# A change to a kernel

A Trainium2 kernel in raw Bass. Each change is traced through the code before it is run; then its result is given, and at the end why.

## The inputs

From the reference program:

~~~python
kernel_name = 'mk_gnn_ffn_d2_gnn_r16_5cc8e7'
~~~

The reference program's inputs, by name, type and shape:

~~~text
x: float32 [6250, 256]
src: int32 [100000]
dst: int32 [100000]
edge_type_8: int32 [100000]
edge_weight: float32 [100000]
L0_gnn_W: float32 [256, 256]
L0_gnn_b: float32 [256]
L0_gnn_W1: float32 [256, 256]
L0_gnn_b1: float32 [256]
L0_gnn_W2: float32 [256, 256]
L0_gnn_b2: float32 [256]
L0_ffn_router_w: float32 [8, 256]
L0_ffn_w1: float32 [8, 256, 256]
L0_ffn_b1: float32 [8, 256]
L0_ffn_w2: float32 [8, 256, 256]
L0_ffn_b2: float32 [8, 256]
L1_gnn_weight: float32 [8, 256, 256]
L1_gnn_h_bias: float32 [256]
L1_gnn_loop_weight: float32 [256, 256]
L1_ffn_router_w1: float32 [256, 128]
L1_ffn_router_b1: float32 [128]
L1_ffn_router_w2: float32 [128, 6]
L1_ffn_router_b2: float32 [6]
L1_ffn_expert_w1: float32 [6, 256, 256]
L1_ffn_expert_b1: float32 [6, 256]
L1_ffn_expert_w2: float32 [6, 256, 256]
L1_ffn_expert_b2: float32 [6, 256]
L1_ffn_expert_w3: float32 [6, 256, 256]
L1_ffn_expert_b3: float32 [6, 256]
~~~

## The kernel

This version passes the check below. Parts that the changes do not touch are left out, as marked.

~~~python
import concourse.bass as bass
from concourse import mybir
from contextlib import ExitStack
f32 = mybir.dt.float32
bf16 = mybir.dt.bfloat16
i32 = mybir.dt.int32
u32 = mybir.dt.uint32
u8 = mybir.dt.uint8
ALU = mybir.AluOpType
ACT = mybir.ActivationFunctionType
AX = mybir.AxisListType.X
ds = bass.ds
N, D, E, P = 6250, 256, 100000, 128
B = -(-N // P)
NP = B * P
U = 6
UH = U // 2
UW = 18
UG = 6
UD = 8
UD_DVE, UD_ACT = range(0, 5), range(5, 8)
T = 800
TG = 7
ROW = 264
BK = B + 1
R0, REL = 8, 8
CAP = NP + P
NT0 = -(-2 * NP // P) + R0 - 1
NS0 = 3
AHEAD = 4
E1 = 6
CB = 7
CN = CB * P
HN = CN // 2
NC = B // CB
BIG = 1024
EPS = 1e-5
DST, SRC, DST_W = 0, 1, 2
PER_ROUND = (U, UW, UW)
HALVES = ((0, (B + 1) // 2), ((B + 1) // 2, B))
ROUNDS_AT, BEFORE_AT = 10, 18
C_IOTA, C_ID, C_TRI, C_ONE, C_ZERO = 0, 128, 256, 384, 512
C_NODE, C_NEG, C_BLK, C_I8, C_REV, C_NEXT, C_N = 768, 817, 867, 917, 925, 932, 939
K_B, K_B1, K_F0, K_R1, K_X1, K_X2, K_N = 0, 2, 4, 20, 21, 33, 45
SQH = 0.5 ** 0.5
def build(nc, x, src_t, dst_t, type_t, weight_t, dst_rows, consts, shifted, bias_cols,
# ... lines 47 to 49 left out
    with ctx:
        def sb(name, shape, dt=f32):
            return ctx.enter_context(nc.sbuf_tensor(name, shape, dt))
        def sem(name):
            return ctx.enter_context(nc.semaphore(name))
        def sems(name, n):
            return [sem(f"{name}{i}") for i in range(n)]
        msgs = nc.dram_tensor("msgs_sorted", [T * P, ROW], f32, kind="Internal").ap()
        hx = nc.dram_tensor("hx_rows", [NP * REL, D], f32, kind="Internal").ap()
        xd = nc.dram_tensor("routed_rows", [R0 * (CAP + P), D], f32, kind="Internal").ap()
        yd = nc.dram_tensor("expert_rows", [NT0 * P, D], f32, kind="Internal").ap()
        X = sb("X", [P, B, D])
# ... lines 62 to 64 left out
        C = sb("C", [P, C_N])
        GW = sb("GW", [P, 4 * 512])
        KC = sb("KC", [P, K_N])
# ... lines 68 to 80 left out
        iota, ident, tri = C[:, C_IOTA:C_IOTA + P], C[:, C_ID:C_ID + P], C[:, C_TRI:C_TRI + P]
        ones, zeros = C[:, C_ONE:C_ONE + P], C[:, C_ZERO:C_ZERO + D]
        XS = R1[:, :].rearrange("p (b d) -> p b d", d=D)
# ... lines 84 to 92 left out
        OHB = R2[:, 0:BK * T // 4].bitcast(u8).rearrange("p (b t) -> p b t", b=BK)
# ... lines 94 to 141 left out
        b2_rows = R2[:, 256:256 + R0 * D].rearrange("p (e d) -> p e d", e=R0)
        x_in0, x_turned0, hidden0, y_out0 = (
            R2[:, 2304 + NS0 * D * i:2304 + NS0 * D * (i + 1)].rearrange("p (s d) -> p s d", s=NS0) for i in range(4))
        w_now0 = R2[:, 5376:5376 + NS0 * 512].rearrange("p (s k o) -> p s k o", s=NS0, k=2)
        y_back0 = R2[:, 6912:6912 + CB * 2 * D].rearrange("p (s a d) -> p s a d", s=CB, a=2)
        idx_back0 = R2[:, 10496:10496 + 2 * CB].bitcast(u32).rearrange("p (s a) -> p s a", s=CB)
# ... lines 148 to 157 left out
        WR = R1[:, R0 * 1024:R0 * 1024 + 2 * REL * D].rearrange("p (k n) -> p k n", k=2)
# ... lines 159 to 176 left out
        HB = sb("HB", [P, D])
        RW = sb("RW", [P, 2, 8])
# ... lines 179 to 182 left out
        PS = ctx.enter_context(nc.psum_tensor("PS", [P, 8, 512], f32))
        PB = [PS[:, i, :] for i in range(8)]
# ... lines 185 to 189 left out
        def phase_end(e):
            k = phases[id(e)] = phases.get(id(e), 0) + 1
            e.drain().then_inc(phase_done, 1)
            e.wait_ge(phase_done, 5 * k)
        class Chain:
            def __init__(self, e, s):
                self.e, self.s, self.base, self.n = e, s, 0, 0
            def link(self, ins):
                ins.then_inc(self.s, 1)
                self.n += 1
                self.e.wait_ge(self.s, self.base + self.n)
            def pause(self):
                self.e.sem_inc(pauses, 1)
            def loop(self, i, per):
                self.start, self.per = self.base + self.n, per
                self.base, self.n = self.start + i * per, 0
            def loop_end(self, count):
                assert self.n == self.per, (self.n, self.per)
                self.base, self.n = self.start + count * self.per, 0
        pauses, loads_begun = sem("pauses"), sem("loads_begun")
        dve_step, pool_step = sem("dve_step"), sem("pool_step")
        def block_row(e, which, b):
            row = e.value_load(tab[0:1, ds(b + BK * which, 1)], min_val=0, max_val=2 ** 31 - 1)
            why = "the fields of a table's entry"
            return (nc.s_assert_within(e.snap(row & 1023), 0, T - 1, skip_runtime_bounds_check_because=why),
                    nc.s_assert_within(e.snap((row >> ROUNDS_AT) & 255), 1, T, skip_runtime_bounds_check_because=why),
                    nc.s_assert_within(e.snap(row >> BEFORE_AT), 0, B * T, skip_runtime_bounds_check_because=why))
        def rounds_before(e, which, b):
            if b == 0:
                return 0
            row = e.value_load(tab[0:1, BK * which + b:BK * which + b + 1], min_val=0, max_val=2 ** 31 - 1)
            return nc.s_assert_within(e.snap(row >> BEFORE_AT), b, B * T,
                                      skip_runtime_bounds_check_because="a round per block or more")
        def slot_idx(half, u):
            return idx[:, half * U + u:half * U + u + 1]
        def since(at, start):
            return at if isinstance(start, int) else (at - start) & ((1 << (31 - BEFORE_AT)) - 1)
        def this_round(e, which, lo, before, j, start=0):
            why = "rounds are cut so that a block's last one begins at its last tile or before"
            return (nc.s_assert_within(e.snap(lo + j * PER_ROUND[which]), 0, T - PER_ROUND[which],
                                       skip_runtime_bounds_check_because=why),
                    e.snap((before + j) * PER_ROUND[which]),
                    e.snap(since(before + j, start) * 16))
# ... lines 233 to 254 left out
            sem("logits_mm"), sem("max_made"), sem("probs_made"), sem("picked0_ready"), sem("ranks0"),
            sem("idx0_made"), sem("dispatched"))
        places_saved, tab0_made, tails_cleared, in_b2 = (
            sem("places_saved"), sem("tab0_made"), sem("tails_cleared"), sem("in_b2"))
        row0_in, row0_turned, row0_moved, w0_now, hid0f_mm, hid0f_moved, y0_mm, y0_moved, y0_sent = (
            sems("row0_in", NS0), sem("row0_turned"), sem("row0_moved"), sem("w0_now"), sem("hid0f_mm"),
            sem("hid0f_moved"), sem("y0_mm"), sem("y0_moved"), sems("y0_sent", NS0))
        idx0_copied, y0_added, scales_r = (
            sem("idx0_copied"), sem("y0_added"), sem("scales_r"))
        norm_made, turned, slot_moved = (
            sem("norm_made"), sem("turned"), sem("slot_moved"))
        hid1_mm, hid1_moved, y1_mm, y1_added = sem("hid1_mm"), sem("hid1_moved"), sem("y1_mm"), sem("y1_added")
        pair_mm, pair_act, pair_dve, loop_mm, loop_added = (
            sem("pair_mm"), sem("pair_act"), sem("pair_dve"), sem("loop_mm"), sem("loop_added"))
        hx_out, hx_freed = sem("hx_out"), sem("hx_freed")
        gidx_made, got, oh2_made, row2_used = sem("gidx_made"), sems("got", UW), sem("oh2_made"), sem("row2_used")
        agg_added, agg2_added = sem("agg_added"), sem("agg2_added")
        scales1, norm1_made = sem("scales1"), sem("norm1_made")
        rh_mm, rh_moved, tops_made, gates_made = (
            sem("rh_mm"), sem("rh_moved"), sem("tops_made"), sem("gates_made"))
        comb1_ready, comb1_t, comb1_moved, bias1_mm, bias1_added = (
            sem("comb1_ready"), sem("comb1_t"), sem("comb1_moved"), sem("bias1_mm"), sem("bias1_added"))
        out_done = sem("out_done")
        def y_bank(s):
            return PB[6 + s % 2][:, s // 2 * D:s // 2 * D + D]
        def wait_from_one(e, s, n):
            if not isinstance(n, int) or n > 0:
                e.wait_ge(s, n)
        def tiles0_loop(e, first, step, last):
            for i in range(first, NS0):
                step(i, i % NS0, i // NS0)
            with e.Fori(1, NT0 // NS0 - 1) as j:
                for s in range(NS0):
                    step(e.snap(j * NS0 + s), s, j)
            for i in range(NT0 - NS0, NT0 + last):
                step(i, i % NS0, i // NS0)
        def table0(e, which, i):
            at = tab0[0:1, which * P + i:which * P + i + 1] if isinstance(i, int) else tab0[0:1, ds(i + which * P, 1)]
            return e.value_load(at, min_val=0, max_val=(R0 - 1, R0 * (CAP + P) - P)[which])
        def turn_bank(s):
            return PB[s % 2][:, 0:D].rearrange("p (k n) -> p k n", k=2)
        HIDDEN1 = [(0, 0)] + [x for e in range(E1) for x in ([(0, e + 1)] if e + 1 < E1 else []) + [(1, e)]]
        PE_BIAS, PE_TURN, PE_HIDDEN, PE_LOGITS = 4, 5, 7, 8
        ACT_NORM, ACT_TURNED, ACT_HIDDEN, ACT_PROBS, ACT_GATES = 4, 6, 8, 10, 11
        dst_line = dst_rows.rearrange("(o t) e -> o (t e)", o=1)
        block = ctx.enter_context(nc.Block())
        @block.sync
        def _(sp):
            for to, of in ((C[:, :], consts), (blk_shift[:, :], shifted), (KC[:, :], bias_cols)):
# ... lines 304 to 361 left out
            def load_row(i, s, j):
                row = table0(sp, 1, i)
                wait_from_one(sp, row0_turned, i - 2)
                sp.dma_start(x_in0[:, s, :], xd[ds(row, P), :]).then_inc(row0_in[s], 16)
            tiles0_loop(sp, 0, load_row, 0)
            phase_end(sp)
# ... lines 368 to 387 left out
        def _(pool):
# ... lines 389 to 395 left out
            with pool.Fori(0, T // (2 * UD)) as i:
                for h in range(2):
                    at = pool.snap(i * (2 * UD) + h * UD)
                    pool.wait_ge(blk_made, i * 2 + h + 1)
                    for a in (1, 2):
                        ins = nc.gpsimd.tensor_tensor(wt_blk[:, h, :, a, :], blk_eq[:, h, :, :],
                                                      wt_part[a][:, ds(at, UD)].unsqueeze(2).broadcast_to([P, UD, B]),
                                                      ALU.mult)
                    ins.then_inc(low_made, 1)
            phase_end(pool)
            last_row = pool.to_reg(T * P - 1)
# ... lines 407 to 428 left out
            def scale0(b):
                pool.wait_ge(var_made, b + 1)
                nc.gpsimd.tensor_tensor(rstd0, var0, power0, ALU.pow).then_inc(rstd_made, 1)
            def save0(b):
                pool.wait_ge(norm0_made, b + 1)
                nc.gpsimd.tensor_tensor(X[:, ds(b, 1), :], X[:, ds(b, 1), :], x_norm0.unsqueeze(1),
                                        ALU.add)
                wait_from_one(pool, dispatched, b * 32)
                pool.sem_inc(sends_begun, 1)
                nc.gpsimd.tensor_copy(x_stage, x_norm0).then_inc(norm0_added, 1)
            def dispatch0(b):
                pool.wait_ge(norm0_added, b + 1)
                pool.wait_ge(idx0_made, b + 1)
                pool.sem_inc(sends_begun, 1)
                nc.gpsimd.tensor_copy(SPOT0[:, ds(b, 1), :], idx0.unsqueeze(1))
                nc.gpsimd.tensor_copy(PICK0[:, ds(b, 1), :],
                                      pick0.rearrange("p a e -> p (a e)").unsqueeze(1)).then_inc(places_saved, 1)
                for a in range(2):
                    pool.sem_inc(sends_begun, 1)
                    pool.indirect_dma_start(
                        xd, bass.IndirectOffsetOnAxis(ap=idx0[:, a:a + 1], axis=0), x_stage, None,
                        bounds_check=last_place, oob_is_err=False).then_inc(dispatched, 16)
# ... lines 451 to 463 left out
            def send_row(i, s, j):
                pool.wait_ge(y0_moved, i + 1)
                pool.dma_start(yd[ds(i * P, P), :], y_out0[:, s, :]).then_inc(y0_sent[s], 16)
            tiles0_loop(pool, 0, send_row, 0)
            for k in range(NS0):
                pool.wait_ge(y0_sent[k], NT0 // NS0 * 16)
            phase_end(pool)
            def fetch_back(b, s):
                wait_from_one(pool, y0_added, b - CB + 1)
                pool.sem_inc(gathers_begun, 1)
                nc.gpsimd.tensor_copy(idx_back0[:, s, :].unsqueeze(1),
                                      SPOT0[:, ds(b, 1), :]).then_inc(idx0_copied, 1)
                pool.wait_ge(idx0_copied, b + 1)
                pool.sem_inc(gathers_begun, 1)
                for a in range(2):
                    pool.indirect_dma_start(
                        y_back0[:, s, a, :], None, yd, bass.IndirectOffsetOnAxis(ap=idx_back0[:, s, a:a + 1], axis=0),
                        ).then_inc(got[s], 16)
            def scale_r(b):
                pool.wait_ge(var_made, b + (B + 1))
                nc.gpsimd.tensor_tensor(rstd[:, ds(b, 1)], var_r, power_r, ALU.pow).then_inc(rstd_made, 1)
# ... lines 485 to 513 left out
        def _(act):
# ... lines 515 to 520 left out
            with act.Fori(0, T // (2 * UD)) as i:
                for h in range(2):
                    act.wait_ge(now_made, i * 2 + h + 1)
                    for k, s in enumerate(UD_ACT):
                        ins = nc.scalar.activation(distance[:, h, k, :], iota, ACT.Abs, bias=minus_lo[:, h, s:s + 1])
                    ins.then_inc(dist_made, 1)
                    act.wait_ge(dist_made, i * 2 + h + 1)
                    for k, s in enumerate(UD_ACT):
                        ins = nc.scalar.activation(lo_eq[:, h, s, :], distance[:, h, k, :], ACT.Relu,
                                                   bias=ones[:, 0:1], scale=-1.0)
                    ins.then_inc(lo_made_act, 1)
            act.wait_ge(root_in, 1)
            nc.scalar.activation(sc1[:, :], sc1[:, :], ACT.Sqrt)
# ... lines 534 to 539 left out
            for half, (first_b, end_b) in enumerate(HALVES):
                start = rounds_before(act, DST, first_b)
                with act.Fori(first_b, end_b) as b:
                    lo, rounds, before = block_row(act, DST, b)
                    with act.Fori(0, rounds) as j:
                        t0, n, dmas = this_round(act, DST, lo, before, j, start)
                        for u in range(U):
                            act.wait_ge(scattered[half][u], dmas + 16)
                            nc.scalar.activation(msg[:, half, u, D:D + 1], srcf[:, ds(t0 + u, 1)], ACT.Copy)
                            act.wait_ge(exp_done, n + U + u + 1)
                            nc.scalar.activation(msg[:, half, u, 0:D], PB[u][:, 0:D], ACT.Copy,
                                                 scale=wts[:, ds(t0 + u, 1)]).then_inc(msg_made, 1)
            phase_end(act)
            def begin_sums(b):
                act.wait_ge(agg_turned, b + 1)
                nc.scalar.activation(agg_in, X[:, ds(b, 1), :], ACT.Identity, bias=nmr[:, ds(b, 1)],
                                     scale=rstd[:, ds(b, 1)]).then_inc(agg_begun, 1)
            def head_turned(b):
                act.wait_ge(agg_turned, b + 2)
                nc.scalar.activation(agg_t, PB[2][:, 0:D].rearrange("p (k n) -> p k n", k=2),
                                     ACT.Copy).then_inc(agg_t_made, 1)
            def head_layer(b, made, to, bank, func, k0, signal):
                act.wait_ge(made, b + 1)
                for m in range(2):
                    ins = nc.scalar.activation(to[:, m, :], PB[bank][:, m * P:(m + 1) * P], func,
                                               bias=KC[:, k0 + m:k0 + m + 1])
                ins.then_inc(signal, 1)
            def route_xt(b):
                act.wait_ge(x_turn_mm, b + 1)
                nc.scalar.activation(xt0, PB[4][:, 0:D].rearrange("p (k n) -> p k n", k=2),
                                     ACT.Copy).then_inc(x_turn_moved, 1)
            def route_probs(b):
                act.wait_ge(max_made, b + 1)
                nc.scalar.activation(prob0, PB[5][:, 0:8], ACT.Exp, bias=neg_max0,
                                     accum_out=prob_sum0).then_inc(probs_made, 1)
# ... lines 575 to 589 left out
            with act.Fori(0, B - 2) as i:
                step(act.snap(i + 2), act.snap(i + 1), i)
            step(None, B - 1, B - 2)
            step(None, None, B - 1)
            phase_end(act)
            def normalise():
                with act.Fori(0, NC) as c:
                    for s in range(CB):
                        act.wait_ge(scales_r, c * CB + s + 1)
                        act.wait_ge(slot_moved, c * CB + s + 1)
                        nc.scalar.activation(xn[:, s % 4, :], X[:, ds(c * CB + s, 1), :], ACT.Identity,
                                             bias=nmr[:, ds(c * CB + s, 1)],
                                             scale=rstd[:, ds(c * CB + s, 1)]).then_inc(norm_made, 1)
                        if s:
                            pairs(c, s - 1)
                    pairs(c, CB - 1)
            def pairs(c, s):
                act.wait_ge(hx_freed, c * CB + s + (2 if s == 0 else 1))
                for q in (0, 2):
                    act.wait_ge(pair_mm, c * (4 * CB) + 4 * s + q + 1)
                    nc.scalar.activation(hxs[:, s % 2, q * 512:(q + 1) * 512], PB[2 + q][:, :],
                                         ACT.Copy).then_inc(pair_act, 1)
            def move_row(i, s):
                act.wait_ge(row0_turned, i + 1)
                nc.scalar.activation(x_turned0[:, s, :], PB[s][:, 0:D], ACT.Copy).then_inc(row0_moved, 1)
            def hidden_row(i, s, j):
                if not isinstance(i, int) or i + 1 < NT0:
                    move_row(i + 1, (s + 1) % NS0)
                e = table0(act, 0, i)
                wait_from_one(act, y0_mm, i - 2)
                act.wait_ge(hid0f_mm, i + 1)
                for m in range(2):
                    ins = nc.scalar.activation(hidden0[:, s, m * P:(m + 1) * P], PB[3 + s][:, m * P:(m + 1) * P],
                                               ACT.Gelu, bias=KC[:, ds(e * 2 + (K_F0 + m), 1)])
                ins.then_inc(hid0f_moved, 1)
            move_row(0, 0)
            tiles0_loop(act, 0, hidden_row, 0)
            phase_end(act)
            normalise()
            phase_end(act)
            def norm1(b):
                act.wait_ge(scales1, b + 1)
                nc.scalar.activation(x_norm, X[:, ds(b, 1), :], ACT.Identity, bias=nmr1,
                                     scale=rstd1).then_inc(norm1_made, 1)
            def turned1_out(b):
                act.wait_ge(x_turn_mm, b + (B + 1))
                nc.scalar.activation(x_turned[:, ds(b % 2 * D, D)], PB[1][:, 0:D], ACT.Copy).then_inc(x_turn_moved, 1)
            def router_hidden(b):
                act.wait_ge(rh_mm, b + 1)
                nc.scalar.activation(router_h, PB[2][:, 0:P], ACT.Relu,
                                     bias=KC[:, K_R1:K_R1 + 1]).then_inc(rh_moved, 1)
            def probs(b):
                act.wait_ge(max_made, b + (B + 1))
                nc.scalar.activation(prob[:, 0:E1], PB[1][:, 0:E1], ACT.Exp, bias=neg_max,
                                     accum_out=prob_sum).then_inc(probs_made, 1)
            def gate_exps(b):
                act.wait_ge(tops_made, b + 1)
                nc.scalar.activation(gates, top1[:, 0:2], ACT.Exp, bias=neg_top,
                                     accum_out=gate_sum).then_inc(gates_made, 1)
            stages = {ACT_NORM: norm1, ACT_TURNED: turned1_out, ACT_HIDDEN: router_hidden, ACT_PROBS: probs,
                      ACT_GATES: gate_exps}
            def hidden1(before, b):
                for at, (layer, e) in enumerate(HIDDEN1):
                    for m in range(2):
                        k0 = (K_X1, K_X2)[layer] + 2 * e + m
                        i = 2 * at + m
                        act.wait_ge(hid1_mm, before * (4 * E1) + i + 1)
                        nc.scalar.activation((H1, H2)[layer][:, e % 2, m, :], PB[3 + i % 3][:, 0:P], ACT.Relu,
                                             bias=KC[:, k0:k0 + 1]).then_inc(hid1_moved, 1)
                    if b is not None and at in stages:
                        stages[at](b)
# ... lines 661 to 666 left out
        def _(dve):
# ... lines 668 to 689 left out
            with dve.Fori(0, T // (2 * UD)) as i:
                for h in range(2):
# ... lines 692 to 702 left out
                    for s in UD_DVE:
                        ins = nc.vector.tensor_scalar(lo_eq[:, h, s, :], iota, lo_now[:, s:s + 1], None,
                                                      ALU.is_equal)
                    ins.then_inc(lo_made, 1)
                    nc.vector.tensor_tensor(wt_blk[:, h, :, 0, :], blk_eq[:, h, :, :],
                                            wt_part[0][:, ds(at, UD)].unsqueeze(2).broadcast_to([P, UD, B]),
# ... lines 709 to 826 left out
            def one_hots0(b, n, dmas, k):
                dve.wait_ge(row_in[k], dmas + 16)
                for u in range(UG * k, UG * (k + 1)):
                    dve.wait_ge(row_used, n + u + 1)
                    nc.vector.tensor_scalar(oneh_w[:, u, :], iota, back[:, u, D:D + 1], C[:, ds(b + C_NEG, 1)],
                                            ALU.subtract, ALU.is_equal).then_inc(oh_made, 1)
            def add_sums0(b, rounds_before):
                dve.wait_ge(row_used, rounds_before * UW + 2 * UW)
                dve.wait_ge(agg_begun, b + 1)
                dve.wait_ge(agg_added, rounds_before + 1)
                nc.vector.scalar_tensor_tensor(
                    agg_in.unsqueeze(1), PS[:, ds(b % 2, 1), 0:D], dinv[:, ds(b, 1)], agg_in.unsqueeze(1),
                    ALU.mult, ALU.add).then_inc(agg_added, 1)
            def more_rounds0(b, rounds, before):
                with dve.If(rounds > 1):
                    with dve.Fori(1, rounds) as j:
                        add_sums0(b, before + j - 1)
                        for k in range(UW // UG):
                            one_hots0(b, dve.snap((before + j) * UW), dve.snap((before + j) * 16), k)
            def head_sum(b):
                dve.wait_ge(head_y, b + 1)
                nc.vector.tensor_tensor(X[:, ds(b, 1), :], X[:, ds(b, 1), :], PB[3][:, 0:D],
                                        ALU.add).then_inc(head_added, 1)
                dve.wait_ge(head_added, b + 2)
                ch.pause()
                ch.link(nc.vector.bn_stats(stat0, X[:, ds(b, 1), :]))
                ch.pause()
                ch.link(nc.vector.bn_aggr(mv0, stat0))
                nc.vector.tensor_scalar(var0, mv0[:, 1:2], EPS, None, ALU.add).then_inc(var_made, 1)
            def head_norm(b):
                dve.wait_ge(rstd_made, b + 1)
                dve.wait_ge(norm0_added, b)
                nc.vector.tensor_scalar(x_norm0.unsqueeze(1), X[:, ds(b, 1), :], mv0[:, 0:1], rstd0, ALU.subtract,
                                        ALU.mult).then_inc(norm0_made, 1)
            def route0_max(b):
                dve.wait_ge(logits_mm, b + 1)
                ch.link(nc.vector.tensor_reduce(neg_max0, PB[5][:, 0:8], AX, ALU.max))
                nc.vector.tensor_scalar(neg_max0, neg_max0, -1.0, None, ALU.mult).then_inc(max_made, 1)
# ... lines 865 to 882 left out
            def route0_places(b):
                dve.wait_ge(ranks0, b + 1)
                ch.link(nc.vector.tensor_tensor(place0, PB[5][:, 256:264], cum0, ALU.add))
                ch.link(nc.vector.tensor_tensor(spot0, pick0, place0.unsqueeze(1).broadcast_to([P, 2, R0]), ALU.mult))
                dve.wait_ge(norm0_added, b + 1)
                nc.vector.tensor_tensor(cum0, cum0, PB[5][:, 264:272], ALU.add)
                ch.link(nc.vector.tensor_reduce(place0[:, 0:2], spot0, AX, ALU.add))
                nc.vector.tensor_copy(idx0, place0[:, 0:2]).then_inc(idx0_made, 1)
            def tables0():
# ... lines 892 to 911 left out
                for a in range(2):
                    ins = nc.vector.tensor_copy(tab0[0:1, P * a:P * (a + 1)], PB[4][0:1, P * a:P * (a + 1)])
                ins.then_inc(tab0_made, 1)
            def step(b, head, route, last=False, row=None, next_b=None):
                loaded = None
                if b is not None:
                    lo, rounds, before = row or block_row(dve, SRC, b)
                    n, dmas = dve.snap(before * UW), dve.snap(before * 16)
                    one_hots0(b, n, dmas, 1)
# ... lines 921 to 938 left out
                if b is not None:
                    add_sums0(b, before + rounds - 1)
                    dve.wait_ge(agg_added, before + rounds + 1)
                    dve.sem_inc(agg_ready, 1)
                return loaded
            e8 = C[:, C_I8:C_I8 + 8]
            nc.vector.memset(power0, -0.5)
            nc.vector.tensor_scalar(cum0, e8, float(CAP), None, ALU.mult)
            one_hots0(0, 0, 0, 0)
            step(0, None, None)
            step(1, 0, None)
            with dve.Fori(0, (B - 3) // 2) as pair:
                ch.loop(pair, 26)
                i = dve.snap(pair * 2)
                row = step(dve.snap(i + 2), dve.snap(i + 1), i, next_b=dve.snap(i + 3))
                step(dve.snap(i + 3), dve.snap(i + 2), dve.snap(i + 1), row=row)
            ch.loop_end((B - 3) // 2)
            step(B - 1, B - 2, B - 3, last=True)
            step(None, B - 1, B - 2)
            step(None, None, B - 1)
            tables0()
            phase_end(dve)
            def weights_row(i, s):
                e = table0(dve, 0, i)
                wait_from_one(dve, hid0f_mm, i - 2)
                nc.vector.tensor_copy(w_now0[:, s, :, :].unsqueeze(1), W0[:, ds(e, 1), 0, :, :]).then_inc(w0_now, 1)
            def out_row(i, s, j):
                if not isinstance(i, int) or i + 1 < NT0:
                    weights_row(i + 1, (s + 1) % NS0)
                e = table0(dve, 0, i)
                wait_from_one(dve, y0_sent[s], j * 16)
                dve.wait_ge(y0_mm, i + 1)
                nc.vector.tensor_tensor(y_out0[:, s, :].unsqueeze(1), y_bank(s).unsqueeze(1), b2_rows[:, ds(e, 1), :],
                                        ALU.add).then_inc(y0_moved, 1)
            dve.wait_ge(in_b2, 16)
            dve.wait_ge(in_w0, 16 * 2 * R0)
            weights_row(0, 0)
            ch.link(nc.vector.tensor_tensor(moved_by0, PICK0.rearrange("p b (a e) -> p (b a) e", e=R0),
                                            move0.unsqueeze(1).broadcast_to([P, 2 * B, R0]), ALU.mult))
            ch.link(nc.vector.tensor_reduce(moves0, moved_by0, AX, ALU.add))
            ch.link(nc.vector.tensor_tensor(SPOT0.rearrange("p b a -> p (b a)"), moves0,
                                            SPOT0.rearrange("p b a -> p (b a)"), ALU.add))
            tiles0_loop(dve, 0, out_row, 0)
            phase_end(dve)
            nc.vector.memset(power_r, -0.5)
            dve.wait_ge(in_small, 112)
            def combine(b, s, c):
                dve.wait_ge(got[s], c * 32 + 32)
                for a in range(2):
                    ins = nc.vector.scalar_tensor_tensor(
                        X[:, ds(b, 1), :], y_back0[:, s, a, :].unsqueeze(1), GATE0[:, ds(b, 1), a:a + 1],
                        X[:, ds(b, 1), :], ALU.mult, ALU.add)
                    if a:
                        ins.then_inc(y0_added, 1)
                        dve.wait_ge(y0_added, b + 1)
                    else:
                        ch.link(ins)
                ch.pause()
                ch.link(nc.vector.bn_stats(stat_r, X[:, ds(b, 1), :]))
                dve.wait_ge(rstd_made, b + B)
                ch.pause()
                ch.link(nc.vector.bn_aggr(mv_r, stat_r))
                nc.vector.tensor_scalar(var_r, mv_r[:, 1:2], EPS, None, ALU.add).then_inc(var_made, 1)
            def scales_of(b):
                dve.wait_ge(rstd_made, b + (B + 1))
                nc.vector.scalar_tensor_tensor(nmr[:, ds(b, 1)], mv_r[:, 0:1], -1.0, rstd[:, ds(b, 1)], ALU.mult,
                                               ALU.mult).then_inc(scales_r, 1)
            def block_step(b, s, c, per):
                dve.wait_ge(turned, b + 1)
                nc.vector.tensor_copy(xts[:, s, :, :], turn_bank(s)).then_inc(slot_moved, 1)
                if not isinstance(b, int) or b + 2 < B:
                    n, at = (s + 2) % CB, c + (s + 2) // CB
                    combine(b + 2, n, at)
                    scales_of(b + 2)
                if not isinstance(b, int) or b > 0:
                    pairs(*((c, s - 1) if s else (c - 1, CB - 1)))
            def move_blocks():
# ... lines 1016 to 1028 left out
            def pairs(c, s):
                dve.wait_ge(hx_freed, c * CB + s + (2 if s == 0 else 1))
                for q in (1, 3):
                    dve.wait_ge(pair_mm, c * (4 * CB) + 4 * s + q + 1)
                    nc.vector.tensor_copy(hxs[:, s % 2, q * 512:(q + 1) * 512], PB[2 + q][:, :]).then_inc(pair_dve, 1)
                dve.wait_ge(loop_mm, c * CB + s + 1)
                ch.link(nc.vector.scalar_tensor_tensor(X[:, ds(c * CB + s, 1), :], PB[6 + s % 2][:, 0:D], SQH,
                                                       X[:, ds(c * CB + s, 1), :], ALU.mult, ALU.add))
                nc.vector.tensor_tensor(X[:, ds(c * CB + s, 1), :], X[:, ds(c * CB + s, 1), :], HB[:, :].unsqueeze(1),
                                        ALU.add).then_inc(loop_added, 1)
# ... lines 1039 to 1041 left out
            def one_hots(b, t0, n, us):
                for u in us:
                    dve.wait_ge(row2_used, n + u + 1)
                    nc.vector.tensor_scalar(oneh_l[:, u, :], iota, dstf[:, ds(t0 + u, 1)],
                                            C[:, ds(b + C_NEG, 1)], ALU.subtract,
                                            ALU.is_equal).then_inc(oh2_made, 1)
            def add_sums(b, before, n):
                dve.wait_ge(row2_used, n + 2 * UW)
                nc.vector.scalar_tensor_tensor(
                    X[:, ds(b, 1), :], PB[0][:, 0:D], SQH, X[:, ds(b, 1), :],
                    ALU.mult, ALU.add).then_inc(agg2_added, 1)
                dve.wait_ge(agg2_added, before + 2)
            class Edges:
                def __init__(self, b):
                    self.b = b
                    self.lo, self.rounds, self.before = block_row(dve, DST_W, b)
                    self.t0, self.n, _ = this_round(dve, DST_W, self.lo, self.before, 0)
                def part(self, k):
                    one_hots(self.b, self.t0, self.n, range(UG * k, UG * (k + 1)))
                def rest(self):
                    add_sums(self.b, self.before, self.n)
                    with dve.If(self.rounds > 1):
                        with dve.Fori(1, self.rounds) as j:
                            t0, n, _ = this_round(dve, DST_W, self.lo, self.before, j)
                            one_hots(self.b, t0, n, range(UW))
                            add_sums(self.b, self.before + j, n)
# ... lines 1068 to 1082 left out
            def route_max(b):
                dve.wait_ge(logits_mm, b + (B + 1))
                ch.link(nc.vector.tensor_reduce(neg_max, PB[1][:, 0:E1], AX, ALU.max))
                nc.vector.tensor_scalar(neg_max, neg_max, -1.0, None, ALU.mult).then_inc(max_made, 1)
            def route_top(b):
                dve.wait_ge(probs_made, b + (B + 1))
                ch.link(nc.vector.reciprocal(prob_sum, prob_sum))
                ch.link(nc.vector.tensor_scalar(prob[:, 0:E1], prob[:, 0:E1], prob_sum, None, ALU.mult))
                ch.pause()
                ch.link(nc.vector.max(top1, prob))
                nc.vector.tensor_scalar(neg_top, top1[:, 0:1], -1.0, None, ALU.mult).then_inc(tops_made, 1)
                ch.link(nc.vector.max_index(top1_i, top1, prob))
                ch.link(nc.vector.tensor_copy(top1_f, top1_i))
            def route_gates(b):
                dve.wait_ge(gates_made, b + 1)
                ch.link(nc.vector.reciprocal(gate_sum, gate_sum))
                ch.link(nc.vector.tensor_scalar(gates, gates, gate_sum, None, ALU.mult))
                ch.link(nc.vector.tensor_scalar(eq_a, e8, top1_f[:, 0:1], gates[:, 0:1], ALU.is_equal, ALU.mult))
                ch.link(nc.vector.tensor_scalar(eq_b, e8, top1_f[:, 1:2], gates[:, 1:2], ALU.is_equal, ALU.mult))
                nc.vector.tensor_tensor(comb1, eq_a, eq_b, ALU.add).then_inc(comb1_ready, 1)
                ch.link(nc.vector.tensor_tensor(comb[:, ds(b, 1), :], eq_a.unsqueeze(1), eq_b.unsqueeze(1), ALU.add))
            def route_turned(b):
                dve.wait_ge(comb1_t, b + 1)
                nc.vector.tensor_copy(comb1_s, PB[2][0:8, 0:P]).then_inc(comb1_moved, 1)
            def route_bias(b):
                dve.wait_ge(bias1_mm, b + 1)
                nc.vector.tensor_tensor(X[:, ds(b, 1), :], X[:, ds(b, 1), :], PB[1][:, 0:D],
                                        ALU.add).then_inc(bias1_added, 1)
            def add_expert(b, e):
                dve.wait_ge(y1_mm, b * E1 + e + 1)
                if e:
                    dve.wait_ge(y1_added, b * E1 + e + 2)
                else:
                    dve.wait_ge(bias1_added, b + 2)
                nc.vector.scalar_tensor_tensor(
                    X[:, ds(b, 1), :], PB[6 + e % 2][:, 0:D], comb[:, ds(b, 1), e:e + 1],
                    X[:, ds(b, 1), :], ALU.mult, ALU.add).then_inc(y1_added, 1)
            ORDER = (route_turned, scales, route_bias, 0, "0", 1, "1", 2, route_max, 3, "2", route_top, 4, 5,
                     route_gates)
            def layer1(before, b, after):
                edges = None
                for part in ORDER:
                    if isinstance(part, int):
                        if before is not None:
                            add_expert(before, part)
                    elif isinstance(part, str):
                        if after is not None:
                            edges = edges or Edges(after)
# ... lines 1131 to 1151 left out
        def _(pe):
# ... lines 1153 to 1169 left out
            pe.wait_ge(tables_made, 1)
            pe.transpose(PB[5][0:B, 0:P], two[:, 0, :], ident)
            pe.transpose(PB[5][0:B, P:2 * P], two[:, 1, :], ident).then_inc(tables_turned, 1)
            pe.wait_ge(tables_made, 2)
            pe.transpose(PB[5][0:1, 256:256 + B], ext[:, 0:1], ident[0:B, 0:B])
            pe.transpose(PB[5][0:1, 384:384 + B], ext[:, 1:2], ident[0:B, 0:B]).then_inc(tables_turned, 1)
            phase_end(pe)
            with pe.Fori(0, B) as b:
# ... lines 1178 to 1186 left out
            def layer(weight, m, of, at, n, to, signal):
                for k in range(2):
                    moving = of[:, k, at:at + n] if isinstance(at, int) else of[:, k, ds(at, n)]
                    mm = pe.matmul(to[:, 0:n], weight[:, k, m * P:(m + 1) * P], moving,
                                   start=(k == 0), stop=(k == 1))
                mm.then_inc(signal, 1)
# ... lines 1193 to 1195 left out
            def sum_round(b, n, after):
                for u in range(UW):
                    pe.wait_ge(oh_made, n + u + 1)
                    pe.matmul(PS[:, ds(b % 2, 1), 0:D], oneh_w[:, u, :], back[:, u, 0:D], start=(u == 0),
                              stop=(u == UW - 1)).then_inc(row_used, 1)
                    for stage in after.get(u, ()):
                        stage()
            def head_turn(b):
                pe.wait_ge(agg_ready, b + 3)
                for k in range(2):
                    mm = pe.transpose(PB[2][:, k * P:(k + 1) * P], agg_in[:, k * P:(k + 1) * P], ident)
                mm.then_inc(agg_turned, 1)
            def head_layer(b, ready, w, of, bank, signal):
                pe.wait_ge(ready, b + 1)
                pe.wait_ge(head_added, b + 1)
                for m in range(2):
                    for k in range(2):
                        mm = pe.matmul(PB[bank][:, m * P:(m + 1) * P], w[:, k, m * P:(m + 1) * P], of[:, k, :],
                                       start=(k == 0), stop=(k == 1))
                mm.then_inc(signal, 1)
            def head_out(b):
                pe.wait_ge(hid0_made, b + 1)
                for k in range(2):
                    pe.matmul(PB[3][:, 0:D], hid_t[:, k, :], gw[2][:, k, :], start=(k == 0), stop=False)
                pe.matmul(PB[3][:, 0:D], ones[0:1, :], srow[:, 0:D], start=False, stop=True).then_inc(head_y, 1)
            def route_turn(b):
                pe.wait_ge(norm0_made, b + 1)
                for k in range(2):
                    mm = pe.transpose(PB[4][:, k * P:(k + 1) * P], x_norm0[:, k * P:(k + 1) * P], ident)
                mm.then_inc(x_turn_mm, 1)
            def route_logits(b):
                pe.wait_ge(x_turn_moved, b + 1)
                for k in range(2):
                    mm = pe.matmul(PB[5][:, 0:8], xt0[:, k, :], RW[:, k, :], start=(k == 0), stop=(k == 1))
                mm.then_inc(logits_mm, 1)
            def route_ranks(b):
                pe.wait_ge(picked0_ready, b + 1)
                pe.matmul(PB[5][:, 256:264], tri, picked0, start=True, stop=True)
                pe.matmul(PB[5][:, 264:272], ones, picked0, start=True, stop=True).then_inc(ranks0, 1)
            def step(b, head, route, row=None, next_b=None):
# ... lines 1236 to 1247 left out
                if b is None:
                    for u in sorted(after):
                        for stage in after[u]:
                            stage()
                    return
                lo, rounds, before = row or block_row(pe, SRC, b)
                pe.wait_ge(agg_ready, b + 1)
                sum_round(b, pe.snap(before * UW), after)
                with pe.If(rounds > 1):
                    with pe.Fori(1, rounds) as j:
                        pe.wait_ge(agg_added, before + j + 1)
                        sum_round(b, pe.snap((before + j) * UW), {})
                return loaded[0] if loaded else None
            step(0, None, None)
            step(1, 0, None)
# ... lines 1263 to 1270 left out
            for a in range(2):
                mm = pe.transpose(PB[4][0:1, P * a:P * (a + 1)], which0[:, a:a + 1], ident)
            mm.then_inc(tables_turned, 1)
            phase_end(pe)
            def turn(after):
                with pe.Fori(0, NC) as c:
                    for s in range(CB):
                        pe.wait_ge(norm_made, c * CB + s + 1)
                        pe.wait_ge(slot_moved, c * CB + s + (3 if s == 0 else 2))
                        for h in range(2):
                            mm = pe.transpose(turn_bank(s)[:, h, :], xn[:, s % 4, h * P:(h + 1) * P], ident)
                        mm.then_inc(turned, 1)
                        if s:
                            after(c, s - 1)
                    after(c, CB - 1)
            def relations(c, s):
                pe.wait_ge(slot_moved, c * CB + s + 4)
                for q in range(4):
                    pe.wait_ge((pair_act, pair_dve)[q % 2], c * (2 * CB) + 2 * s + q // 2 + 1)
                    for k in range(2):
                        mm = pe.matmul(PB[2 + q][:, :], xts[:, s, k, :], WR[:, k, 512 * q:512 * (q + 1)],
                                       start=(k == 0), stop=(k == 1))
                    mm.then_inc(pair_mm, 1)
                pe.wait_ge(loop_added, c * CB + s + 1)
                for k in range(2):
                    mm = pe.matmul(PB[6 + s % 2][:, 0:D], xts[:, s, k, :], gw[3][:, k, :],
                                   start=(k == 0), stop=(k == 1))
                mm.then_inc(loop_mm, 1)
            def turn_row(i, s, j):
                pe.wait_ge(row0_in[s], j * 16 + 16)
                for k in range(2):
                    mm = pe.transpose(PB[s][:, k * P:(k + 1) * P], x_in0[:, s, k * P:(k + 1) * P], ident)
                mm.then_inc(row0_turned, 1)
            def y_row(i, s):
                e = table0(pe, 0, i)
                pe.wait_ge(hid0f_moved, i + 1)
                wait_from_one(pe, y0_moved, i - 1)
                for k in range(2):
                    mm = pe.matmul(y_bank(s).unsqueeze(1), hidden0[:, s, k * P:(k + 1) * P], W0[:, ds(e, 1), 1, k, :],
                                   start=(k == 0), stop=(k == 1))
                mm.then_inc(y0_mm, 1)
            def expert_row(i, s, j):
                if not isinstance(i, int) or i + 1 < NT0:
                    turn_row(i + 1, (s + 1) % NS0, j + (s + 1) // NS0)
                pe.wait_ge(row0_moved, i + 1)
                pe.wait_ge(w0_now, i + 1)
                for m in range(2):
                    for k in range(2):
                        mm = pe.matmul(PB[3 + s][:, m * P:(m + 1) * P], w_now0[:, s, k, m * P:(m + 1) * P],
                                       x_turned0[:, s, k * P:(k + 1) * P], start=(k == 0), stop=(k == 1))
                mm.then_inc(hid0f_mm, 1)
                if not isinstance(i, int) or i > 0:
                    y_row(i - 1, (s + NS0 - 1) % NS0)
            pe.wait_ge(in_w0, 16 * 2 * R0)
            turn_row(0, 0, 0)
            tiles0_loop(pe, 0, expert_row, 0)
            y_row(NT0 - 1, (NT0 - 1) % NS0)
            phase_end(pe)
            pe.wait_ge(in_wr, 16 * REL)
            turn(relations)
            phase_end(pe)
            def row_of(b):
                return (b,) + block_row(pe, DST_W, b) if b is not None else None
            def edge_sums(row):
                b, lo, rounds, before = row
                def one_round(j):
                    t0, n, dmas = this_round(pe, DST_W, lo, before, j)
                    pe.wait_ge(agg2_added, before + j + 1)
                    for u in range(UW):
                        pe.wait_ge(oh2_made, n + u + 1)
                        pe.wait_ge(got[u], dmas + (16 + (NC * 32 if u < CB else 0)))
                        pe.matmul(PB[0][:, 0:D], oneh_l[:, u, :], rows_in[:, u, :], start=(u == 0),
                                  stop=(u == UW - 1)).then_inc(row2_used, 1)
# ... lines 1344 to 1347 left out
            def turned_half(b, k):
                return x_turned[:, ds(b % 2 * D + k * P, P)]
            def turn1(b):
                pe.wait_ge(norm1_made, b + 1)
                pe.wait_ge(bias1_added, b + 1)
                for k in range(2):
                    mm = pe.transpose(PB[1][:, k * P:(k + 1) * P], x_norm[:, k * P:(k + 1) * P], ident)
                mm.then_inc(x_turn_mm, 1)
            def router1(b):
                pe.wait_ge(x_turn_moved, b + (B + 1))
                for k in range(2):
                    mm = pe.matmul(PB[2][:, 0:P], RW1[:, k, :], turned_half(b, k), start=(k == 0), stop=(k == 1))
                mm.then_inc(rh_mm, 1)
            def router2(b):
                pe.wait_ge(rh_moved, b + 1)
                pe.matmul(PB[1][:, 0:E1], router_h, RW2[:, :], start=True, stop=False)
                pe.matmul(PB[1][:, 0:E1], ones[0:1, :], srow[:, D:D + E1], start=False, stop=True).then_inc(logits_mm, 1)
            def comb_turn(b):
                pe.wait_ge(comb1_ready, b + 1)
                pe.transpose(PB[2][0:8, 0:P], comb1, ident).then_inc(comb1_t, 1)
            def bias1(b):
                pe.wait_ge(comb1_moved, b + 1)
                pe.matmul(PB[1][:, 0:D], comb1_s, brow[:, D:2 * D], start=True, stop=True).then_inc(bias1_mm, 1)
            def output1(b, e):
                pe.wait_ge(hid1_moved, b * (4 * E1) + 2 * HIDDEN1.index((1, e)) + 5)
                pe.wait_ge(y1_added, b * E1 + e + 1)
                for k in range(2):
                    mm = pe.matmul(PB[6 + e % 2][:, 0:D], H2[:, e % 2, k, :], W1[:, e, 2, k, :],
                                   start=(k == 0), stop=(k == 1))
                mm.then_inc(y1_mm, 1)
# ... lines 1378 to 1411 left out
_OUT = (N, D)
def _lay_out(a):
    import numpy as np
    def tiles(v, pad):
        v = np.concatenate([v, np.full(T * P - E, pad, v.dtype)])
        return np.ascontiguousarray(v.reshape(T, P).T)
    def cols(*vs):
        return np.concatenate([v.reshape(-1, P).T for v in vs], axis=1)
    a = {k: np.asarray(v) for k, v in a.items()}
    consts = np.zeros((P, C_N), np.float32)
# ... lines 1422 to 1433 left out
    dst, src = a["dst"].astype(np.int32, copy=False), a["src"].astype(np.int32, copy=False)
    return {
        "x": np.concatenate([a["x"], np.zeros((NP - N, D), np.float32)]),
        "src_t": tiles(src, NP),
# ... lines 1438 to 1456 left out
def kernel(**inputs):
    import concourse.bacc as bacc
    from concourse.bass_utils import run_bass_kernel_spmd
    nc = bacc.Bacc("TRN2", target_bir_lowering=False, num_devices=1)
    arrays = {f"in_{k}": v for k, v in _lay_out(inputs).items()}
    args = {k[3:]: nc.dram_tensor(k, v.shape, mybir.dt.from_np(v.dtype), kind="ExternalInput").ap()
            for k, v in arrays.items()}
    out = nc.dram_tensor("out", _OUT, f32, kind="ExternalOutput").ap()
    build(nc, out=out, **args)
    r = run_bass_kernel_spmd(nc, [arrays], core_ids=[0])
    return r.results[0]["out"]
~~~

## The check

Each version is built for the chip and then run in the instruction-level simulator with its race detector on. The run must end, and the outputs must be finite and agree with the reference within bounds. A version can fail by a data race, a semaphore race, a deadlock, NaN or inf, wrong values, a read of memory that it has not written, or a refusal by the build. The simulator fills memory that was never written with NaN and refuses most reads of bytes that still belong to an earlier tile.

## Change 1, to the kernel above

~~~diff
--- before.py
+++ after.py
@@ -963,8 +963,8 @@
                 wait_from_one(dve, hid0f_mm, i - 2)
                 nc.vector.tensor_copy(w_now0[:, s, :, :].unsqueeze(1), W0[:, ds(e, 1), 0, :, :]).then_inc(w0_now, 1)
             def out_row(i, s, j):
-                if not isinstance(i, int) or i + 1 < NT0:
-                    weights_row(i + 1, (s + 1) % NS0)
+                if not isinstance(i, int) or i + 2 < NT0:
+                    weights_row(i + 2, (s + 2) % NS0)
                 e = table0(dve, 0, i)
                 wait_from_one(dve, y0_sent[s], j * 16)
                 dve.wait_ge(y0_mm, i + 1)
@@ -973,6 +973,7 @@
             dve.wait_ge(in_b2, 16)
             dve.wait_ge(in_w0, 16 * 2 * R0)
             weights_row(0, 0)
+            weights_row(1, 1)
             ch.link(nc.vector.tensor_tensor(moved_by0, PICK0.rearrange("p b (a e) -> p (b a) e", e=R0),
                                             move0.unsqueeze(1).broadcast_to([P, 2 * B, R0]), ALU.mult))
             ch.link(nc.vector.tensor_reduce(moves0, moved_by0, AX, ALU.add))
~~~

### Trace

1. The hunks.
- Hunk 1, `out_row` on the vector engine: the prefetch becomes `weights_row(i + 2, (s + 2) % NS0)` under the guard `i + 2 < NT0`. It touches `w_now0` slots, `W0`, `tab0`, and semaphores `w0_now` and `hid0f_mm`.
- Hunk 2, prologue: `weights_row(1, 1)` is added after `weights_row(0, 0)`. It writes `w_now0[:, 1]` and increments `w0_now`.

2. Constants. B = 49, NP = 6272, 2·NP/P = 98, so NT0 = 98 + 8 − 1 = 105 and NT0 // NS0 = 35. `tiles0_loop` runs i = 0, 1, 2 as ints, then `Fori(1, 34)` with j = 1..33 and i = 3..101 as registers, then i = 102, 103, 104 as ints.

3. Is every tile copied once, into the slot its reader uses? The prologue copies tiles 0 and 1 into slots 0 and 1. `out_row(0)` copies tile 2 into slot 2 and `out_row(1)` copies tile 3 into slot 0. `out_row(50)`, with s = 2, copies tile 52 into slot 1, and 52 % 3 = 1. The last register trip, i = 101, copies tile 103. `out_row(102)` passes 104 < 105 and copies tile 104 into slot 2. Rows 103 and 104 copy nothing. That gives 105 increments of `w0_now` in tile order. `expert_row(t, s)` reads `w_now0[:, s]` with s = t % 3 after `pe.wait_ge(w0_now, i + 1)`; value t + 1 still means tile t, and the final need of 105 is met.

4. Can a copy overwrite a slot still being read? The copy of tile t replaces tile t − 3. `wait_from_one(dve, hid0f_mm, i - 2)` demands t − 2 increments, which covers tiles 0..t − 3. The increment sits on the last of the four matmuls. The Trainium skill, "PSUM — Partial Sum Buffer", states that matmuls start and complete in program order, so all four reads are finished. Tile 3 needs value 1 and tile 104 needs 102. For tiles 1 and 2 the count is not positive and the wait is skipped; slots 1 and 2 get their first write of this phase there, after `phase_end(dve)`.

5. Is there a cycle? In `out_row(i)` the copy of tile i + 2 needs `hid0f_mm` ≥ i, the hidden matmuls of tile i − 1. On the tensor engine these follow `y_row(i - 3)` and `y_row(i - 2)` as issued. The order is hidden(i − 2), y(i − 3), hidden(i − 1), y(i − 2), so only `y_row(i - 3)` precedes them. It needs `y0_moved` ≥ i − 4, which is given by `out_row(i - 5)`. The hidden matmuls need `w0_now` ≥ i, tile i − 1, copied in `out_row(i - 3)`. Both lie earlier in the vector stream. By hand: `out_row(0)` copies tile 2, then needs `y0_mm` ≥ 1, which comes from `y_row(0)` inside `expert_row(1)`; that needs `w0_now` ≥ 2, supplied by the prologue. `out_row(1)` needs `hid0f_mm` ≥ 1, already given by `expert_row(0)`. Progress holds through row 104, fed by the closing `y_row(NT0 - 1, ...)`.

6. Did `w0_now` carry an ordering for other buffers? Before, `w0_now` ≥ t + 1 implied that the vector engine had entered `out_row(t - 1)`; now it implies only `out_row(t - 2)`. Each shared buffer is tested against that weaker fact.
- `y_bank(s)` is bank 6 columns 0:256, bank 7 columns 0:256, and bank 6 columns 256:512 for s = 0, 1, 2. The PSUM page above requires guarding by bank, not by address. `y_row(r)` has `wait_from_one(pe, y0_moved, i - 1)`, so reads of rows 0..r − 2 are complete, and only row r − 1 is left open by this line.
- For s = 1 and s = 2, row r − 1 uses the other bank. For s = 0, row r − 1 has slot 2, which is also bank 6.

7. Does `y_row(3)` collide with the read in `out_row(2)`? `y_row(3)` writes bank 6 columns 0:256 inside `expert_row(4)`. Its own waits are `hid0f_moved` ≥ 4 and `y0_moved` ≥ 2 (rows 0 and 1). `expert_row(4)` needs `w0_now` ≥ 5, tile 4.
- Before the change, tile 4 was copied in `out_row(3)`, behind the add of `out_row(2)` in the vector queue. The same PSUM page calls that queue strict FIFO, so the bank-6 read of row 2 stood ahead of the increment that released `y_row(3)`.
- After the change, tile 4 is copied at the head of `out_row(2)`, before its add. That add needs `y0_mm` ≥ 3, from `y_row(2)` in `expert_row(3)`.

8. Does another chain order them? `hid0f_moved` ≥ 4 comes from `hidden_row(3)`, which needs `row0_turned` ≥ 5, `y0_mm` ≥ 1 and `hid0f_mm` ≥ 4, all tensor-engine signals. `turn_row(5)` needs `row0_in`, whose load depends on `row0_turned` only. `row0_moved` comes from the scalar engine. None passes through `y0_moved` ≥ 3. The vector read of bank 6 columns 256:512 and the matmul write of bank 6 columns 0:256, on all 128 partitions, are unordered. This recurs at r = 6, 9, up to 102. The add can also be delayed by `y0_sent[s]`, a DMA completion, which widens the overlap. The next tile's copy sits behind the add, but it gates only `expert_row(5)`.

9. Remaining places. The same-address reuse of `y_bank` (row r − 3) is closed by `y0_moved` ≥ r − 1. The added prologue copy follows a copy to another slot and precedes a `moved_by0` write whose definition is left out. `tab0` index 104 is below 128. No operand kind is new.

10. Weighing. Counts, slots and progress close. The PSUM bank 6 ordering, formerly implied through `w0_now`, is lost from row 3 onward. The forecast is a bank conflict reported as a data race; a detector that tracks only bytes would let the version pass.

Verdict before the run: it fails with a data race (chance of passing: 22 in 100).

### Result

The version failed with a data race.

~~~text
PsumBankConflict: PSUM bank conflict (core 0): PE WRITE(PS) and the earlier DVE READ(PS) both use PSUM bank 6, partitions 0-31, and nothing orders them: the earlier instruction is DVE instruction #5175 and engine PE is only synchronized with DVE instructions through #5174.
Prior Instruction I-5713 : DVE TensorTensor out=[dt.float32@R2_set+5120:[[12544, 128], [1, 256]]] in=[dt.float32@PS_set+3328:[[4096, 128], [1, 256]], dt.float32@R2_set:R[DVE_tmp_5720][[12544, 128], [1, 256]]] op=AluOpType.add  update:S[y0_moved]++1
Current Instruction I-9831 :  PE Matmult out=[dt.float32@PS_set+3072:[[4096, 128], [1, 256]]] in=[dt.float32@R1_set:R[PE_tmp_9829][[12544, 128], [1, 256]], dt.float32@R2_set+3840:[[12544, 128], [1, 128]]] start_tensor_calc=True stop_tensor_calc=False tile_size=(128, 128) tile_position=(0, 0) 
~~~

## Trying a fix

Step 7 found it: PS offset 3328 is the bank-6 half that `out_row(2)` reads (DVE #5175), 3072 the half `y_row(3)` writes; PE's last ordering, #5174, is the instruction before the add. For `s == 0`, `y_row` must itself wait for row i − 1's add.

~~~diff
--- before.py
+++ after.py
@@ -1306,5 +1306,5 @@
                 e = table0(pe, 0, i)
                 pe.wait_ge(hid0f_moved, i + 1)
-                wait_from_one(pe, y0_moved, i - 1)
+                wait_from_one(pe, y0_moved, i if s == 0 else i - 1)
                 for k in range(2):
                     mm = pe.matmul(y_bank(s).unsqueeze(1), hidden0[:, s, k * P:(k + 1) * P], W0[:, ds(e, 1), 1, k, :],
~~~

For slot 0 the count i covers rows 0 to i − 1, so the slot-2 read of bank 6 is finished before the write; slot 2 is covered already, since i − 1 includes row i − 2. No cycle arises: `out_row(i - 1)` needs `y_row(i - 1)`, issued one `expert_row` earlier. Row 0 still skips the wait. The remaining risk is that the early slot-1 copy overlaps a buffer whose definition is left out. Chance of passing: 88 in 100.

The patched version passed the check.

The run confirms that slot 0's explicit wait cures the conflict in the simulator, though the patched version was not run on a chip. "must itself wait" is too strong: a copy placed behind the add would also order the pair, at the price of the change. The message identifies the slots; its rows are inferred. Given up is the overlap of each slot-0 `y_row` with the preceding row's add; the prefetch stays.

## Why change 1 failed

The Trainium skill, "PSUM — Partial Sum Buffer", gives the rule: two engines that access one bank and quadrant at the same time collide even at disjoint columns. On a chip an overlap would end with status 1004 and mostly wrong reads (not run).

Before the change, `pe.wait_ge(w0_now, i + 1)` kept the two accesses apart, because the copy that it counted stood behind the preceding row's add in the vector queue.

The trace in hindsight. Step 7 decided it, after step 6 found slots 0 and 2 in bank 6. Step 8 showed that no other chain passes through `y0_moved` ≥ 3.

One sentence of step 5 is false: "these follow `y_row(i - 3)` and `y_row(i - 2)` as issued". The hidden matmuls of tile i − 1 precede `y_row(i - 2)`, as that step's next sentence states.

The result settles the doubt in step 10 about "a detector that tracks only bytes": it reports by bank and partitions. Step 9 left `moved_by0` open, whose definition is left out; the patched version keeps the added prologue copy and passes.

To carry over. When a prefetch is issued earlier in an engine's queue, list what its semaphore used to imply about the instructions it now precedes. Test each PSUM bank that two slots share, by bank and quadrant and not by column, against the waits and queue orders that remain.
